# A change to a kernel

A Trainium2 kernel in raw Bass. Each change is traced through the code before it is run; then its result is given, and at the end why.

## The inputs

From the reference program:

~~~python
kernel_name = 'mk_xattn_ffn_d2_seqx_r4_0da4d4'
~~~

The reference program's inputs, by name, type and shape:

~~~text
x: float32 [16, 112, 256]
ctx_1024: float32 [16, 375, 256]
L0_xattn_Wqkv: float32 [256, 768]
L0_xattn_bqkv: float32 [768]
L0_xattn_Wqkv_aux: float32 [256, 768]
L0_xattn_bqkv_aux: float32 [768]
L0_xattn_Wo: float32 [256, 256]
L0_xattn_bo: float32 [256]
L0_xattn_g: float32 [16]
L0_ffn_W1: float32 [8, 256, 512]
L0_ffn_b1: float32 [8, 512]
L0_ffn_W2: float32 [8, 512, 256]
L0_ffn_b2: float32 [8, 256]
L0_ffn_Wr: float32 [256, 8]
L0_ffn_br: float32 [8]
L1_xattn_Wk: float32 [256, 256]
L1_xattn_Wv: float32 [256, 256]
L1_xattn_bv: float32 [256]
L1_xattn_Wq: float32 [256, 256]
L1_xattn_bq: float32 [256]
L1_xattn_Wo: float32 [256, 256]
L1_xattn_bo: float32 [256]
L1_ffn_Wg: float32 [256, 16]
L1_ffn_w1: float32 [16, 256, 1024]
L1_ffn_w2: float32 [16, 1024, 256]
~~~

## The kernel

This version passes the check below. Parts that the changes do not touch are left out, as marked.

~~~python
import math
from contextlib import ExitStack
import concourse.bass as bass
from concourse import mybir
F32 = mybir.dt.float32
BF16 = mybir.dt.bfloat16
I32 = mybir.dt.int32
ALU = mybir.AluOpType
ACT = mybir.ActivationFunctionType
AX = mybir.AxisListType.X
B, T, D = 16, 112, 256
S = 375
# ... lines 13 to 23 left out
P = 128
E0, F0 = 8, 512
ROW_TILES = B * T // P
TILES = ROW_TILES + E0 - 1
# ... lines 28 to 30 left out
REGION = N + P
ROW0 = D + 1
# ... lines 33 to 41 left out
class Item:
    def __init__(self, i, c, n, unroll=2):
        self.i, self.c, self.n, self.unroll = i, c, n, unroll
        self.parity = c % 2
        self.quarter = c % 4
        self.third = c % 3
    def __sub__(self, k):
        return Item(self.i, self.c - k, self.n, self.unroll)
    def __add__(self, k):
        return Item(self.i, self.c + k, self.n, self.unroll)
    def number(self, per=1):
        return per * self.c if isinstance(self.i, int) else self.i * (self.unroll * per) + per * self.c
    def count(self, per=1, plus=0):
        const = per * self.c + plus
        assert const > (0 if self.looped() else -1)
        return const if isinstance(self.i, int) else self.i * (self.unroll * per) + const
    def looped(self):
        return not isinstance(self.i, int)
    def turn(self, per=16, plus=0, of=2):
        const = per * (self.c // of) + plus
        assert const > (0 if self.looped() else -1)
        return const if isinstance(self.i, int) else self.i * (self.unroll // of * per) + const
    def at(self):
        return bass.ds(self.number(), 1)
    def rows(self, size):
        return bass.ds(self.number(size), size)
    def real(self):
        return self.looped() or 0 <= self.c < self.n
def steps(engine, step, n, first, last, end, unroll=2):
# ... lines 71 to 85 left out
def program(nc, a, out):
    with ExitStack() as ctx:
# ... lines 88 to 91 left out
        def sem(name):
            handle = nc.alloc_semaphore(name=name)
            if g.phase_sems is not None:
                g.phase_sems.append(handle)
            return handle
# ... lines 97 to 106 left out
        g.sb, g.sem, g.dram = sb, sem, dram
        g.psum = ctx.enter_context(nc.psum_tensor("psum", [P, 8, 512], F32))
        g.bank = [g.psum[:, k, :] for k in range(8)]
        g.xs = sb("xs", [T, B, D])
        g.ident = sb("ident", [P, P])
# ... lines 112 to 115 left out
        g.sorted0 = dram("sorted0", (E0 * REGION + P, ROW0))
# ... lines 117 to 139 left out
            g.w1 = sb("w1", [P, E0, 2, F0], F32, layer0)
# ... lines 141 to 146 left out
def ffn0_views(g):
# ... lines 148 to 150 left out
    last = g.stacks[:, 0, :]
    at = 0
# ... lines 153 to 162 left out
def attention0(nc, a, g_):
    sem, dram, psum, bank, xs, ident, ident16 = g_.sem, g_.dram, g_.psum, g_.bank, g_.xs, g_.ident, g_.ident16
    neg_half, eps = g_.neg_half, g_.eps
    with ExitStack() as phase:
# ... lines 167 to 233 left out
        def _(sp):
# ... lines 235 to 247 left out
            def load_expert(e):
                to_1 = g_.w1[:, e.at(), :, :].rearrange("p o k f -> p (o k) f")
                sp.dma_start(to_1, a["L0_ffn_W1"][e.at()].rearrange("o (k p) f -> p (o k) f", p=P)).then_inc(g_.s_w0, 16)
# ... lines 251 to 257 left out
            def step(b):
                if (b + 1).real():
                    if not isinstance(b.i, int) or b.c >= 1:
                        sp.wait_ge(s["ct_mm"], b.count())
                        sp.sem_inc(s["sp_turns"], 1)
# ... lines 263 to 265 left out
                if b.real():
# ... lines 267 to 276 left out
                    sp.sem_inc(s["sp_turns"], 1)
# ... lines 278 to 282 left out
                if b.c == FIRST + E0:
                    sp.wait_ge(r.own["emptied"], 2)
                    sp.dma_start(g_.sorted0[E0 * REGION:E0 * REGION + P, :], g_.empty[:, :]).then_inc(g_.s_zero, 16)
# ... lines 286 to 316 left out
        def _(pool):
# ... lines 318 to 324 left out
            pool.memset(ident[:, :], 0.0).then_inc(s["consts"], 1)
# ... lines 326 to 346 left out
            def step(b):
# ... lines 348 to 355 left out
                if b.real():
                    for k, (rest, parts, need) in enumerate(((q_rest, q_parts, 5), (k_rest, k_parts, 6))):
                        pool.wait_ge(s["rest_done"], b.count(6, need))
                        pool.sem_inc(s["pool_turns"], 1)
# ... lines 360 to 368 left out
        def _(act):
# ... lines 370 to 379 left out
            def load_rest():
                act.dma_start(r.w[:, :, :], a["L0_ffn_Wr"].rearrange("(k p) e -> p k e", p=P)).then_inc(r.own["loaded"], 16)
                act.dma_start(r.bias[:, :], a["L0_ffn_br"].rearrange("(o e) -> o e", o=1).broadcast_to((T, E0))).then_inc(r.own["loaded"], 16)
# ... lines 383 to 391 left out
            def high_k(b, h):
                nc.scalar.activation(k_parts[b.parity][:, 0, h, 0:S], bank[(0, 3)[h]][:, 0:S], ACT.Identity,
                                     bias=bias_t[:, h, 2:3]).then_inc(s["high_done"], 1)
            def step(b):
# ... lines 396 to 408 left out
                if b.real():
# ... lines 410 to 414 left out
                    if (b - 2).real():
                        act.wait_ge(s_spill[b.parity], (b - 2).turn(16, 16))
# ... lines 417 to 420 left out
                if (b - 2).real():
                    n = b - 2
                    act.wait_ge(s["mt_mm"], n.count(1, 1))
                    if (b - 3).real():
                        act.wait_ge(s_mr[(b - 3).parity], (b - 3).turn(16, 16))
# ... lines 426 to 442 left out
                if b.real():
                    if (b - 2).real():
                        act.wait_ge(s_stack[(b - 2).third], (b - 2).turn(192, 192, 3))
# ... lines 446 to 450 left out
                    for h in range(2):
                        for o, high in enumerate((k_parts[b.parity][:, 0, h, S:KV], q_parts[b.parity][:, 0, h, :])):
                            nc.scalar.activation(high, bank[2][:, (2 * h + o) * T:(2 * h + o + 1) * T],
                                                 ACT.Identity, bias=bias_t[:, h, 1 - o:2 - o]).then_inc(s["high_done"], 1)
# ... lines 455 to 465 left out
        def _(dve):
            def ln(b):
# ... lines 468 to 472 left out
                dve.sem_inc(s["dve_turns"], 1)
# ... lines 474 to 510 left out
            def normalise(n, u):
# ... lines 512 to 514 left out
                dve.sem_inc(s["dve_turns"], 1)
# ... lines 516 to 592 left out
        def _(pe):
# ... lines 594 to 607 left out
            def turn(n, u):
                pe.wait_ge(s["pv_out"], n.count(2, u + 1))
                for g in range(2):
                    for o in range(2):
                        k = 2 * g + o
                        last = nc.tensor.transpose(bank[6 + u][0:T, k * P:(k + 1) * P], pv[u][:, g, o, :], ident[:, :])
                last.then_inc(s["turned_mm"], 1)
            def turn_back(n, u):
                pe.wait_ge(s["mixed_made"], n.count(2, u + 1))
                nc.tensor.transpose(bank[6 + u][:, 0:T], mixed_rows[:, u, :], ident[0:T, 0:T]).then_inc(s["mixed_mm"], 1)
            def max_scores(n, k):
                if k == 0:
                    pe.wait_ge(s_stack[n.third], n.turn(192, 192, 3))
# ... lines 621 to 672 left out
            def step(b):
                if (b - 3).real():
# ... lines 675 to 679 left out
                    pe.wait_ge(s_mr[n.parity], n.turn(16, 16))
# ... lines 681 to 694 left out
                if b.real():
# ... lines 696 to 699 left out
                    pe.wait_ge(s_ctx[b.parity], b.turn(32, 32))
                    turn_context(b, 1)
                if (b - 4).real():
                    if (b - 3).real():
                        pe.wait_ge(s["exp_done"], (b - 3).count(16, 15))
                    r.turn(pe, b - 4, ident)
                if (b - 3).real():
                    values(b - 3, 15)
                if b.real():
# ... lines 709 to 713 left out
                    for h in range(2):
                        last = nc.tensor.transpose(bank[0][:, h * T:(h + 1) * T], xn[b.parity][:, h * P:(h + 1) * P], ident[0:T, 0:T])
# ... lines 716 to 723 left out
                if (b - 3).real():
                    turn(b - 3, 0)
                    turn(b - 3, 1)
# ... lines 727 to 750 left out
                if b.real():
# ... lines 752 to 755 left out
                    if not b.looped() and b.c == 0:
# ... lines 757 to 780 left out
def batch_routing(nc, g, phase, experts, region, tag, scores, scored, counts, acc):
# ... lines 782 to 785 left out
    r.down = sb("down", [T, experts])
    r.before = sb("before", [T, T], BF16)
# ... lines 788 to 797 left out
    r.place_i = [sb(f"place_i{p}", [T, 1], I32) for p in range(2)]
    s = {n: g.sem(f"{tag}_{n}") for n in "made steps chosen started counted placed placing over pool_turns".split()}
    scattered = [g.sem(f"{tag}_scattered{p}") for p in range(2)]
    r.s, r.scattered = s, scattered
    CHOICE, PLACING = 4, 3
    def constants(pool):
        nc.gpsimd.iota(r.number[:, :], [[T, B]], base=0, channel_multiplier=1,
                       allow_small_or_imprecise_dtypes=True).then_inc(s["made"], 1)
        nc.gpsimd.iota(r.down[:, :], [[-1, experts]], base=experts, channel_multiplier=0,
                       allow_small_or_imprecise_dtypes=True).then_inc(s["made"], 1)
        nc.gpsimd.memset(r.ones[:, :], 1.0).then_inc(s["made"], 1)
        nc.gpsimd.memset(r.before[:, :], 1.0).then_inc(s["made"], 1)
        pool.wait_ge(s["made"], 4)
        nc.gpsimd.affine_select(out=r.before[:, :], in_=r.before[:, :], compare_op=ALU.is_gt, fill=0.0, base=0,
                                pattern=[[1, T]], channel_multiplier=-1).then_inc(s["made"], 1)
        nc.gpsimd.memset(acc[0][:, :], 0.0).then_inc(s["made"], 1)
        pool.wait_ge(s["made"], 6)
    def choose(dve, n, bias=None):
        if not n.looped() and n.c == 0:
            dve.wait_ge(s["made"], 6)
        dve.wait_ge(scored, n.count(1, 1))
        if bias is None:
            nc.vector.tensor_copy(r.logits[:, :], scores(n)).then_inc(s["steps"], 1)
        else:
            nc.vector.tensor_tensor(r.logits[:, :], scores(n), bias, ALU.add).then_inc(s["steps"], 1)
# ... lines 823 to 825 left out
        nc.vector.scalar_tensor_tensor(out=r.cand[:, :], in0=r.logits[:, :], scalar=r.best[:, :], in1=r.down[:, :],
# ... lines 827 to 830 left out
        nc.vector.tensor_scalar(r.onehot[:, :], r.down[:, :], r.first[:, :], None, ALU.is_equal).then_inc(s["chosen"], 1)
        nc.vector.tensor_scalar(r.start[:, :], r.first[:, :], -float(region), float(experts * region), ALU.mult, ALU.add).then_inc(s["started"], 1)
    def count(pe, n):
        pe.wait_ge(s["chosen"], n.count(1, 1))
        if (n - 1).real():
            pe.wait_ge(s["placing"], (n - 1).count(PLACING, 2))
        nc.tensor.matmul(counts, r.before[:, :], r.onehot[:, :], start=True, stop=False)
        nc.tensor.matmul(counts, r.ones[:, :], acc[n.parity][:, :], start=False, stop=True).then_inc(s["counted"], 1)
# ... lines 839 to 853 left out
    def scatter(pool, n, rows, to, places):
        pool.wait_ge(s["placed"], n.count(1, 1))
        pool.sem_inc(s["pool_turns"], 1)
        pool.indirect_dma_start(out=to, out_offset=bass.IndirectOffsetOnAxis(r.place_i[n.parity][:, 0:1], 0),
# ... lines 858 to 862 left out
    r.constants, r.choose, r.count, r.place_rows, r.place_done = constants, choose, count, place_rows, place_done
# ... lines 864 to 867 left out
def router0(nc, g, phase, turn_bank, count_bank):
    def sb(name, shape, dt=F32):
        return g.sb(f"r0_{name}", shape, dt, phase)
    s = {n: g.sem(f"r0_{n}") for n in "loaded emptied stats mv eps rstd normed turned xt scored dve_turns".split()}
# ... lines 872 to 874 left out
    r.bias = sb("bias", [T, E0])
# ... lines 876 to 878 left out
    r.rows = [sb(f"rows{p}", [T, ROW0]) for p in range(2)]
    r.xt = sb("xt", [P, 2, T])
    r.own = s
    acc, width = g.acc, ROW0
# ... lines 883 to 886 left out
    def stats(dve, n, xs, x_ready):
        dve.wait_ge(x_ready, n.count(1, 1))
        dve.sem_inc(s["dve_turns"], 1)
        nc.vector.bn_stats(r.stat[:, :], xs[:, n.at(), :].rearrange("t o d -> t (o d)")).then_inc(s["stats"], 1)
        dve.wait_ge(s["stats"], n.count(1, 1))
        dve.sem_inc(s["dve_turns"], 1)
# ... lines 893 to 898 left out
    def norm(dve, n, xs):
        dve.wait_ge(s["rstd"], n.count(1, 1))
        if (n - 2).real():
            dve.wait_ge(r.scattered[n.parity], (n - 2).turn(16, 16))
            dve.wait_ge(s["turned"], (n - 2).count(1, 1))
        nc.vector.tensor_scalar(r.rows[n.parity][:, 0:D], xs[:, n.at(), :].rearrange("t o d -> t (o d)"), r.mv[:, 0:1], r.deviation[:, 1:2],
                                ALU.subtract, ALU.mult).then_inc(s["normed"], 1)
        nc.vector.tensor_copy(r.rows[n.parity][:, width - 1:width], r.number[:, n.at()])
    def turn(pe, n, ident):
        pe.wait_ge(s["normed"], n.count(1, 1))
        for h in range(2):
            last = nc.tensor.transpose(turn_bank[:, h * T:(h + 1) * T], r.rows[n.parity][:, h * P:(h + 1) * P], ident[0:T, 0:T])
        last.then_inc(s["turned"], 1)
# ... lines 912 to 916 left out
    def score(pe, n):
        if not n.looped() and n.c == 0:
# ... lines 919 to 923 left out
    r.empty_rows, r.stats, r.rstd, r.norm, r.turn, r.copy_in, r.score = empty_rows, stats, rstd, norm, turn, copy_in, score
    return r
def ffn0(nc, a, g):
    bank = g.bank
    K2 = F0 // P
    with ExitStack() as phase:
        def sb(name, shape, dt=F32):
            return g.sb("f0_" + name, shape, dt, phase)
# ... lines 932 to 936 left out
        b1 = sb("b1", [P, E0, K2])
        ones = sb("ones", [T, 1], BF16)
        tile_no = sb("tile_no", [1, TILES])
        edges = sb("edges", [1, ROW_TILES])
        regions = sb("regions", [1, E0])
        nexts = sb("nexts", [1, E0])
        nexts_i = sb("nexts_i", [1, E0], I32)
        taken = sb("taken", [1, E0])
        over = sb("over", [1, E0, ROW_TILES])
        one_row = sb("one_row", [1, E0])
        tiles_of = sb("tiles_of", [1, E0])
        tiles_to = sb("tiles_to", [1, E0])
        passed = sb("passed", [1, TILES, E0])
        ends = sb("ends", [1, TILES, E0])
        owner = sb("owner", [1, TILES])
        start = sb("start", [1, TILES])
        local = sb("local", [1, TILES])
        inside = sb("inside", [1, TILES])
# ... lines 955 to 963 stand in the diff
                nc.gpsimd.iota(t[:, :], [[step, n]], base=0, channel_multiplier=0,
                               allow_small_or_imprecise_dtypes=True).then_inc(s["made"], 1)
            nc.gpsimd.memset(one_row[:, :], 1.0).then_inc(s["made"], 1)
            nc.gpsimd.memset(ones[:, :], 1.0).then_inc(s["made"], 1)
        def lay_out_pe(pe):
            pe.wait_ge(s["made"], 5)
            nc.tensor.matmul(bank[5][0:1, 0:E0], ones[:, :], g.acc[B % 2][:, :], start=True, stop=True).then_inc(s["summed"], 1)
            def product(to, left, right):
                for m in range(2):
                    for k in range(2):
                        last = nc.tensor.matmul(to[:, m * D:(m + 1) * D], left[:, k, m * P:(m + 1) * P], right[:, k, :],
                                                start=(k == 0), stop=(k == 1))
                return last
            pe.wait_ge(g.s_qk, 32)
            product(bank[1], weights["Wq"], weights["Wk"]).then_inc(s["setup_mm"], 1)
            pe.wait_ge(g.s_vo, 32)
            for k in range(2):
                for m in range(2):
                    last = nc.tensor.transpose(bank[0][:, k * D + m * P:k * D + (m + 1) * P], weights["Wo"][:, m, k * P:(k + 1) * P], g.ident[:, :])
            last.then_inc(s["setup_mm"], 1)
# ... lines 984 to 988 left out
            last.then_inc(s["setup_mm"], 1)
            pe.wait_ge(s["setup_copy"], 1)
            product(bank[2], weights["Wv"], wo_t).then_inc(s["setup_mm"], 1)
            pe.wait_ge(s["setup_copy"], 3)
            for k in range(2):
                last = nc.tensor.matmul(bank[4][0:T, 0:D], bv_wide[:, k, :], wo_t[:, k, :], start=(k == 0), stop=(k == 1))
            last.then_inc(s["setup_mm"], 1)
            pe.wait_ge(g.s_b1, 16)
            nc.tensor.transpose(bank[6][:, 0:E0 * K2], b1_rows[:, :], g.ident[0:E0 * K2, 0:E0 * K2]).then_inc(s["b1_mm"], 1)
            pe.wait_ge(s["step"], TABLE)
            pe.wait_ge(s["b1_made"], 1)
            pe.wait_ge(s["setup_copy"], SETUP)
            pe.wait_ge(s["row_made"], 1)
            pe.wait_ge(g.s_w2, 16 * E0)
        def pad(engine, experts):
            engine.wait_ge(s["nexts_ready"], 1)
            for e in experts:
                at = engine.value_load(nexts_i[0:1, e:e + 1], min_val=0, max_val=E0 * REGION - P)
                engine.dma_start(g.sorted0[bass.ds(at, P), :], g.empty[:, :]).then_inc(s["padded"], 16)
        def lay_out_sp(sp):
            pad(sp, range(0, E0 // 2))
            sp.wait_ge(s["padded"], 16 * E0)
            sp.wait_ge(s["step"], TABLE)
        def lay_out_act(act):
            pad(act, range(E0 // 2, E0))
            act.wait_ge(s["setup_mm"], 2)
            nc.scalar.copy(wo_t[:, :, :], bank[0][:, :].rearrange("p (k d) -> p k d", k=2)).then_inc(s["setup_copy"], 1)
            nc.scalar.copy(g.w_qk[:, :, :], bank[1][:, :].rearrange("p (k d) -> p k d", k=2)).then_inc(s["setup_copy"], 1)
            act.wait_ge(g.s_biases, 16 * 6)
            nc.scalar.copy(bv_wide[:, :, :], bv[:, :].rearrange("p (k o) -> p k o", o=1).broadcast_to((P, 2, T))).then_inc(s["setup_copy"], 1)
            act.wait_ge(s["setup_mm"], 4)
            nc.scalar.mul(g.u[:, :], bank[3][:, 0:2], D ** -0.5).then_inc(s["setup_copy"], 1)
            nc.scalar.copy(g.w_vo[:, :, :], bank[2][:, :].rearrange("p (k d) -> p k d", k=2)).then_inc(s["setup_copy"], 1)
            act.wait_ge(s["setup_copy"], SETUP)
            act.wait_ge(s["step"], TABLE)
            act.wait_ge(s["b1_made"], 1)
        def lay_out_dve(dve):
            step = s["step"]
            vec = nc.vector
            def wide(t, rows, to):
                pattern = "t (o e) -> t o e" if rows else "t (j o) -> t j o"
                return t[:, :].rearrange(pattern, o=1).broadcast_to(to)
            dve.wait_ge(s["made"], 5)
            dve.wait_ge(s["summed"], 1)
            vec.tensor_tensor(nexts[:, :], bank[5][0:1, 0:E0], regions[:, :], ALU.add).then_inc(step, 1)
            dve.wait_ge(step, 1)
            vec.tensor_copy(nexts_i[:, :], nexts[:, :]).then_inc(s["nexts_ready"], 1)
            vec.tensor_copy(taken[:, :], bank[5][0:1, 0:E0]).then_inc(step, 1)
            dve.wait_ge(step, 2)
            vec.tensor_tensor(over[:, :, :], wide(taken, False, (1, E0, ROW_TILES)), wide(edges, True, (1, E0, ROW_TILES)),
                              ALU.is_gt).then_inc(step, 1)
            dve.wait_ge(step, 3)
            vec.tensor_reduce(tiles_of[:, :], over[:, :, :], AX, ALU.add).then_inc(step, 1)
            dve.wait_ge(step, 4)
            vec.tensor_tensor_scan(tiles_to[:, :], one_row[:, :], tiles_of[:, :], 0.0, ALU.mult, ALU.add).then_inc(step, 1)
            dve.wait_ge(step, 5)
            vec.tensor_tensor(passed[:, :, :], wide(tiles_to, True, (1, TILES, E0)), wide(tile_no, False, (1, TILES, E0)),
                              ALU.is_le).then_inc(step, 1)
            dve.wait_ge(step, 6)
            vec.tensor_reduce(owner[:, :], passed[:, :, :], AX, ALU.add).then_inc(step, 1)
            vec.tensor_tensor(ends[:, :, :], passed[:, :, :], wide(tiles_to, True, (1, TILES, E0)), ALU.mult).then_inc(step, 1)
            dve.wait_ge(step, 8)
            vec.tensor_reduce(start[:, :], ends[:, :, :], AX, ALU.max).then_inc(step, 1)
            vec.tensor_scalar(inside[:, :], owner[:, :], float(E0), float(P), ALU.is_lt, ALU.mult).then_inc(step, 1)
            vec.tensor_scalar(owner_i[:, :], owner[:, :], float(E0 - 1), None, ALU.min).then_inc(step, 1)
            dve.wait_ge(step, 9)
            vec.tensor_tensor(local[:, :], tile_no[:, :], start[:, :], ALU.subtract).then_inc(step, 1)
            dve.wait_ge(step, 12)
            vec.tensor_tensor(local[:, :], local[:, :], inside[:, :], ALU.mult).then_inc(step, 1)
            dve.wait_ge(step, 13)
            vec.scalar_tensor_tensor(out=offset[:, :], in0=owner[:, :], scalar=float(REGION), in1=local[:, :],
                                     op0=ALU.mult, op1=ALU.add).then_inc(step, 1)
            dve.wait_ge(step, 14)
            vec.tensor_copy(offset_i[:, :], offset[:, :]).then_inc(step, 1)
            dve.wait_ge(step, 15)
            dve.wait_ge(s["b1_mm"], 1)
            vec.tensor_copy(b1[:, :, :], bank[6][:, 0:E0 * K2].rearrange("p (e f) -> p e f", e=E0)).then_inc(s["b1_made"], 1)
            dve.wait_ge(s["b1_made"], 1)
            dve.wait_ge(s["setup_mm"], 5)
            vec.tensor_tensor(g.row[:, :], bank[4][0:T, 0:D], g.row[:, :], ALU.add).then_inc(s["row_made"], 1)
            dve.wait_ge(s["row_made"], 1)
# ... lines 1070 to 1082 stand in the diff
            with block:
                @block.sync
# ... lines 1085 to 1106 stand in the diff
                            load_w(nc, sp, a, g, Item(0, j.c // 4, E1, 4), 1 + j.c // 2 % 2)
                    for c in range(end):
                        step(Item(0, c, TILES))
                    sp.wait_ge(g.s_zero, 16 * (1 + E1 * C1 // P))
                @block.gpsimd
# ... lines 1112 to 1125 stand in the diff
                            pool.indirect_dma_start(out=g.made0, out_offset=bass.IndirectOffsetOnAxis(index[n.quarter][:, 0:1], 0),
                                                    in_=y[n.parity][:, :], in_offset=None, bounds_check=N - 1,
                                                    oob_is_err=False).then_inc(s_out[n.parity], 16)
                    lay_out_pool(pool)
                    tile_steps(pool, step)
                    pool.wait_ge(s_out[0], 16 * ((TILES + 1) // 2))
                    pool.wait_ge(s_out[1], 16 * (TILES // 2))
                @block.scalar
                def _(act):
# ... lines 1135 to 1219 stand in the diff
    with ExitStack() as phase:
        def sb(name, shape, dt=F32):
            return g.sb("a1_" + name, shape, dt, phase)
        def pair(name, shape, dt=F32):
            return [sb(f"{name}{p}", shape, dt) for p in range(2)]
        def psem(name):
            return [g.sem(f"a1_{name}{p}") for p in range(2)]
        made = pair("made", [T, D])
        xn2, xn3 = pair("xn2", [T, D]), pair("xn3", [T, D])
        xt2, xt3 = pair("xt2", [P, 2, T]), pair("xt3", [P, 2, T])
        stats2, stats3 = sb("stats2", [T, 6]), sb("stats3", [T, 6])
        mv2, mv3 = sb("mv2", [T, 2]), sb("mv3", [T, 2])
        rstd2, rstd3 = sb("rstd2", [T, 2]), sb("rstd3", [T, 2])
        q = pair("q", [P, 2, T])
        ct = pair("ct", [P, 2, S])
        cin = pair("ctx", [KC, NC, D])
        w_qk, w_vo, u, row, wg = g.w_qk, g.w_vo, g.u, g.row, g.wg
        neg_max, total, inverse = pair("neg_max", [T, 1]), pair("total", [T, 1]), pair("inverse", [T, 1])
# ... lines 1238 to 1240 left out
        s = {n: g.sem("a1_" + n) for n in """x2 stats2 mv2 eps2 rstd2 xn2 xc t2 xt2 q_mm q scored maxed
            prob tp prob_t mix_mm mix out_mm inverse x3 stats3 mv3 eps3 rstd3 xn3 x3_stored rows shifted expd t3 xt3 logits_mm dve_turns sp_turns""".split()}
# ... lines 1243 to 1249 left out
        with block:
            @block.sync
            def _(sp):
                def load_cin(b):
                    src = a["ctx_1024"][b.at()].rearrange("o (c k) d -> k (o c) d", k=KC)
                    sp.dma_start(cin[b.parity][:, :, :], src).then_inc(s_cin[b.parity], 16)
                def load_made(b):
                    if (b - 2).real():
                        sp.wait_ge(s["x2"], (b - 2).count(1, 1))
                        sp.sem_inc(s["sp_turns"], 1)
                    sp.dma_start(made[b.parity][:, :], g.made0[b.rows(T), :]).then_inc(s_made[b.parity], 16)
                def load_ct(b):
                    sp.dma_start(ct[b.parity][:, :, :], g.ct_dram[b.at()].rearrange("o p k n -> p (o k) n")).then_inc(s_ct[b.parity], 16)
                load_made(Item(0, 0, B))
                def step(b):
                    if (b + 1).real():
                        load_made(b + 1)
                    if b.real():
                        if (b - 2).real():
                            sp.wait_ge(s["scored"], (b - 2).count(1, 1))
                            sp.sem_inc(s["sp_turns"], 1)
                        load_ct(b)
                    if (b - 1).real():
                        n = b - 1
                        if (n - 2).real():
                            sp.wait_ge(s["mix_mm"], (n - 2).count(1, 1))
                            sp.sem_inc(s["sp_turns"], 1)
                        load_cin(n)
                    if (b - 3).real():
                        sp.wait_ge(s["x3"], (b - 3).count(1, 1))
                        sp.sem_inc(s["sp_turns"], 1)
                        sp.dma_start(out[(b - 3).at()].rearrange("o t d -> t (o d)"), xs[:, (b - 3).at(), :].rearrange("t o d -> t (o d)")).then_inc(s["x3_stored"], 16)
# ... lines 1282 to 1289 left out
            def _(pool):
                def ahead(b):
                    rstd_of(pool, b, 2, mv2, rstd2)
                    pool.wait_ge(s["xn2"], b.count(1, 1))
                    stream = xs[:, b.at(), :].rearrange("t o d -> t (o d)")
                    nc.gpsimd.tensor_tensor(stream, stream, row[:, :], ALU.add).then_inc(s["xc"], 1)
                r.constants(pool)
                ahead(Item(0, 0, B))
# ... lines 1298 to 1307 left out
            def _(act):
                def step(b):
                    if b.real():
# ... lines 1311 to 1313 left out
                        nc.scalar.copy(xt2[b.parity][:, :, :], bank[2][:, 0:2 * T].rearrange("p (k t) -> p k t", k=2)).then_inc(s["xt2"], 1)
                    if (b - 1).real():
# ... lines 1316 to 1320 left out
                        nc.scalar.activation(prob[n.parity][:, :], bank[0][0:T, 0:S], ACT.Exp, bias=neg_max[n.parity][:, :],
# ... lines 1322 to 1328 left out
                    if b.real():
# ... lines 1330 to 1332 left out
                        for h in range(2):
                            nc.scalar.activation(q[b.parity][:, h, :], bank[6][:, h * T:(h + 1) * T], ACT.Identity,
                                                 bias=u[:, h:h + 1], scale=D ** -0.5).then_inc(s["q"], 1)
# ... lines 1336 to 1350 left out
                    if (b - 3).real():
                        n = b - 3
                        act.wait_ge(s["xn3"], n.count(1, 1))
                        if (n - 2).real():
                            act.wait_ge(r.scattered[n.parity], (n - 2).turn(16, 16))
                        nc.scalar.copy(rows[n.parity][:, 0:D], xn3[n.parity][:, :])
                        nc.scalar.copy(rows[n.parity][:, D:2 * D], xs[:, n.at(), :].rearrange("t o d -> t (o d)")).then_inc(s["rows"], 1)
                attention_steps(act, step)
            @block.vector
            def _(dve):
                def mean(b, k, stats, mv):
                    stream = xs[:, b.at(), :].rearrange("t o d -> t (o d)")
                    nc.vector.bn_stats(stats[:, :], stream).then_inc(s[f"stats{k}"], 1)
                    dve.wait_ge(s[f"stats{k}"], b.count(1, 1))
                    dve.sem_inc(s["dve_turns"], 1)
                    nc.vector.bn_aggr(mv[:, :], stats[:, :]).then_inc(s[f"mv{k}"], 1)
                def norm(b, k, mv, rstd, xn, t_done, row_done=None):
                    stream = xs[:, b.at(), :].rearrange("t o d -> t (o d)")
# ... lines 1369 to 1374 left out
                def add_made(b):
                    stream = xs[:, b.at(), :].rearrange("t o d -> t (o d)")
                    dve.wait_ge(s_made[b.parity], b.turn(16, 16))
                    nc.vector.tensor_tensor(stream, stream, made[b.parity][:, :], ALU.add).then_inc(s["x2"], 1)
                    dve.wait_ge(s["x2"], b.count(1, 1))
                    dve.sem_inc(s["dve_turns"], 1)
                    mean(b, 2, stats2, mv2)
                add_made(Item(0, 0, B))
                norm(Item(0, 0, B), 2, mv2, rstd2, xn2, s["t2"])
                def step(b):
# ... lines 1385 to 1400 left out
                    if (b - 2).real():
# ... lines 1402 to 1405 left out
                        stream = xs[:, n.at(), :].rearrange("t o d -> t (o d)")
# ... lines 1407 to 1409 left out
                        dve.sem_inc(s["dve_turns"], 1)
# ... lines 1411 to 1415 left out
                    if (b - 4).real():
# ... lines 1417 to 1421 left out
                        nc.vector.tensor_copy(rows[n.parity][:, 2 * D + 1:ROW1], r.number[:, n.at()])
# ... lines 1423 to 1427 left out
            def _(pe):
                def step(b):
                    if b.real():
                        pe.wait_ge(s["xn2"], b.count(1, 1))
                        if (b - 1).real():
                            pe.wait_ge(s["xt2"], (b - 1).count(1, 1))
                        for h in range(2):
                            last = nc.tensor.transpose(bank[2][:, h * T:(h + 1) * T], xn2[b.parity][:, h * P:(h + 1) * P], ident[0:T, 0:T])
                        last.then_inc(s["t2"], 1)
                    if (b - 1).real():
                        n = b - 1
                        pe.wait_ge(s_ct[n.parity], n.turn(16, 16))
# ... lines 1440 to 1445 left out
                    if (b - 2).real():
                        n = b - 2
                        pe.wait_ge(s_cin[n.parity], n.turn(16, 16))
# ... lines 1449 to 1456 left out
                    if b.real():
                        pe.wait_ge(s["xt2"], b.count(1, 1))
# ... lines 1459 to 1462 left out
                        for h in range(2):
                            for k in range(2):
                                last = nc.tensor.matmul(bank[6][:, h * T:(h + 1) * T], w_qk[:, k, h * P:(h + 1) * P], xt2[b.parity][:, k, :],
                                                        start=(k == 0), stop=(k == 1))
                        last.then_inc(s["q_mm"], 1)
                    if (b - 3).real():
# ... lines 1469 to 1472 left out
                        for h in range(2):
                            last = nc.tensor.transpose(bank[3][:, h * T:(h + 1) * T], xn3[n.parity][:, h * P:(h + 1) * P], ident[0:T, 0:T])
# ... lines 1475 to 1512 left out
def ffn1(nc, a, out, g):
    bank = g.bank
    KF = F1 // P
    out_rows = out.rearrange("b t d -> (b t) d")
    s = {n: g.sem("f1_" + n) for n in "x_mm x_copy up hid_a hid_v down down_copy index_ready sp_turns pool_turns".split()}
    s_in = [g.sem(f"f1_rows_loaded{p}") for p in range(2)]
    s_out = [g.sem(f"f1_rows_stored{p}") for p in range(2)]
    with ExitStack() as experts:
        def tb(name, shape, dt=F32):
            return [g.sb(f"e1_{name}{p}", shape, dt, experts) for p in range(2)]
        x_in = [g.sb(f"e1_x_in{k}", [C1, ROW1], F32, experts) for k in range(4)]
        index = [g.sb(f"e1_index{k}", [C1, 1], I32, experts) for k in range(4)]
        xt, hid, y = tb("xt", [P, 2, C1]), tb("hid", [P, KF, C1]), tb("y", [C1, D])
        block = nc.Block()
        with block:
            @block.sync
            def _(sp):
                def load(e):
                    if (e - 4).real():
                        sp.wait_ge(s["index_ready"], (e - 4).count(1, 1))
                        sp.sem_inc(s["sp_turns"], 1)
                        sp.wait_ge(s["down_copy"], (e - 4).count(1, 1))
                        sp.sem_inc(s["sp_turns"], 1)
                    sp.dma_start(x_in[e.quarter][:, :], g.sorted1[e.rows(C1), :]).then_inc(s_in[e.parity], 16)
                load(Item(0, 0, E1, 4))
                load(Item(0, 1, E1, 4))
                def step(e):
                    if (e + 2).real():
                        sp.wait_ge(s["x_mm"], e.count(1, 1))
                        sp.sem_inc(s["sp_turns"], 1)
                        load(e + 2)
                    if (e + 4).real():
                        sp.wait_ge(s["up"], e.count(2, 2))
                        sp.sem_inc(s["sp_turns"], 1)
                        load_w(nc, sp, a, g, e + 4, 1)
                    if (e - 1).real() and (e + 3).real():
                        sp.wait_ge(s["down"], (e - 1).count(1, 1))
                        sp.sem_inc(s["sp_turns"], 1)
# ... lines 1551 to 1553 left out
            def _(pool):
                def step(e):
                    if e.real():
                        pool.wait_ge(s_in[e.parity], e.turn(16, 16))
                        pool.sem_inc(s["pool_turns"], 1)
                        if (e - 4).real():
                            pool.wait_ge(s_out[e.parity], (e - 4).turn(16, 16))
                            pool.sem_inc(s["pool_turns"], 1)
                        nc.gpsimd.tensor_copy(index[e.quarter][:, :], x_in[e.quarter][:, ROW1 - 1:ROW1]).then_inc(s["index_ready"], 1)
                    if (e - 2).real():
                        n = e - 2
                        pool.wait_ge(s["index_ready"], n.count(1, 1))
                        pool.wait_ge(s["down_copy"], n.count(1, 1))
                        pool.sem_inc(s["pool_turns"], 1)
# ... lines 1568 to 1574 left out
            def _(act):
                def step(e):
                    if e.real():
                        act.wait_ge(s["x_mm"], e.count(1, 1))
                        if (e - 2).real():
                            act.wait_ge(s["up"], (e - 2).count(2, 2))
                        nc.scalar.copy(xt[e.parity][:, :, :], bank[4 + e.parity][:, 0:2 * C1].rearrange("p (k t) -> p k t", k=2)).then_inc(s["x_copy"], 1)
                    if (e - 1).real():
                        n = e - 1
                        act.wait_ge(s["up"], n.count(2, 1))
                        if (n - 2).real():
                            act.wait_ge(s["down"], (n - 2).count(1, 1))
                        nc.scalar.activation(hid[n.parity][:, 0:KF // 2, :], bank[2 * n.parity][:, 0:4 * C1].rearrange("p (f t) -> p f t", f=KF // 2),
                                             ACT.Relu).then_inc(s["hid_a"], 1)
                steps(act, step, E1, 3, E1 - 2, E1 + 1, 4)
            @block.vector
            def _(dve):
                def step(e):
                    if (e - 2).real():
                        n = e - 2
                        dve.wait_ge(s["down"], n.count(1, 1))
                        if (n - 2).real():
                            dve.wait_ge(s_out[n.parity], (n - 2).turn(16, 16))
                        rows = x_in[n.quarter]
                        nc.vector.scalar_tensor_tensor(out=y[n.parity][:, :], in0=bank[6 + n.parity][0:C1, 0:D], scalar=rows[:, 2 * D:2 * D + 1],
                                                       in1=rows[:, D:2 * D], op0=ALU.mult, op1=ALU.add).then_inc(s["down_copy"], 1)
                    if (e - 1).real():
                        n = e - 1
                        dve.wait_ge(s["up"], n.count(2, 2))
                        if (n - 2).real():
                            dve.wait_ge(s["down"], (n - 2).count(1, 1))
# ... lines 1606 to 1609 left out
            def _(pe):
                def transpose_in(e):
                    pe.wait_ge(s_in[e.parity], e.turn(16, 16))
                    if (e - 2).real():
                        pe.wait_ge(s["x_copy"], (e - 2).count(1, 1))
                    for h in range(2):
                        last = nc.tensor.transpose(bank[4 + e.parity][:, h * C1:(h + 1) * C1], x_in[e.quarter][:, h * P:(h + 1) * P], g.ident[0:C1, 0:C1])
                    last.then_inc(s["x_mm"], 1)
                transpose_in(Item(0, 0, E1, 4))
                def step(e):
                    if e.real():
                        pe.wait_ge(s["x_copy"], e.count(1, 1))
                        pe.wait_ge(g.s_ring1[e.quarter], e.turn(16, 16, 4))
# ... lines 1623 to 1625 left out
                        for f in range(KF):
# ... lines 1627 to 1629 left out
                            if f % 4 == 3:
                                last.then_inc(s["up"], 1)
                    if (e + 1).real():
                        transpose_in(e + 1)
                    if (e - 1).real():
                        n = e - 1
                        pe.wait_ge(g.s_ring2[n.quarter], n.turn(16, 16, 4))
                        pe.wait_ge(s["hid_a"], n.count(1, 1))
                        pe.wait_ge(s["hid_v"], n.count(1, 1))
                        if (n - 2).real():
                            pe.wait_ge(s["down_copy"], (n - 2).count(1, 1))
# ... lines 1641 to 1643 left out
                        last.then_inc(s["down"], 1)
# ... lines 1645 to 1658 left out
~~~

## The check

Each version is built for the chip and then run in the instruction-level simulator with its race detector on. The run must end, and the outputs must be finite and agree with the reference within bounds. A version can fail by a data race, a semaphore race, a deadlock, NaN or inf, wrong values, a read of memory that it has not written, or a refusal by the build. The simulator fills memory that was never written with NaN and refuses most reads of bytes that still belong to an earlier tile.

## Change 1, to the kernel above

~~~diff
--- before.py
+++ after.py
@@ -955,9 +955,9 @@
         offset = sb("offset", [1, TILES])
         owner_i = sb("owner_i", [1, TILES], I32)
         offset_i = sb("offset_i", [1, TILES], I32)
-        s = {n: g.sem("f0_" + n) for n in """b1_mm b1_made setup_mm setup_copy row_made made summed step nexts_ready padded x_mm x_copy up up_copy back back_copy down down_copy
+        s = {n: g.sem("f0_" + n) for n in """b1_mm b1_made setup_mm setup_copy row_made made summed step nexts_ready padded x_mm x_copy w1_taken up hid down down_copy
             index_ready sp_turns pool_turns""".split()}
-        s_in = [g.sem(f"f0_tile_loaded{p}") for p in range(2)]
+        s_in = [g.sem(f"f0_tile_loaded{k}") for k in range(4)]
         s_out = [g.sem(f"f0_tile_stored{p}") for p in range(2)]
         def lay_out_pool(pool):
             for t, step, n in ((tile_no, 1, TILES), (edges, P, ROW_TILES), (regions, REGION, E0)):
@@ -1070,13 +1070,15 @@
         with ExitStack() as tiles:
             def tb(name, shape, dt=F32):
                 return g.sb(name, shape, dt, tiles)
-            x_in = [tb(f"t0_in{p}", [P, ROW0]) for p in range(2)]
-            index = [tb(f"t0_index{p}", [P, 1], I32) for p in range(4)]
+            x_in = [tb(f"t0_in{k}", [P, ROW0]) for k in range(4)]
+            index = [tb(f"t0_index{k}", [P, 1], I32) for k in range(4)]
             xt2 = [tb(f"t0_xt{p}", [P, 2, P]) for p in range(2)]
-            up = [tb(f"t0_up{p}", [P, F0]) for p in range(2)]
+            w1_now = [tb(f"t0_w1_{p}", [P, 2, F0]) for p in range(2)]
             hid = [tb(f"t0_hid{p}", [P, K2, P]) for p in range(2)]
             y = [tb(f"t0_y{p}", [P, D]) for p in range(2)]
-            end = TILES + 2
+            end = TILES + 1
+            def up_bank(j, f):
+                return bank[4 * j.parity + f // 2]
             def tile_steps(engine, step):
                 steps(engine, step, TILES, 6, TILES - 3, end, 4)
             block = nc.Block()
@@ -1085,22 +1087,21 @@
                 def _(sp):
                     def load(j):
                         at = sp.value_load(offset_i[0:1, j.at()], min_val=0, max_val=E0 * REGION)
-                        if (j - 2).real():
-                            sp.wait_ge(s["x_mm"], (j - 2).count(1, 1))
+                        if (j - 4).real():
+                            sp.wait_ge(s["x_mm"], (j - 4).count(1, 1))
+                            sp.wait_ge(s["index_ready"], (j - 4).count(1, 1))
                             sp.sem_inc(s["sp_turns"], 1)
-                            sp.wait_ge(s["index_ready"], (j - 2).count(1, 1))
-                            sp.sem_inc(s["sp_turns"], 1)
-                        sp.dma_start(x_in[j.parity][:, :], g.sorted0[bass.ds(at, P), :]).then_inc(s_in[j.parity], 16)
+                        sp.dma_start(x_in[j.quarter][:, :], g.sorted0[bass.ds(at, P), :]).then_inc(s_in[j.quarter], 16)
                     lay_out_sp(sp)
-                    load(Item(0, 0, TILES))
-                    load(Item(0, 1, TILES))
+                    for c in range(4):
+                        load(Item(0, c, TILES))
                     def clear_places(part):
                         places = g.sorted1[part * P:(part + 1) * P, :].rearrange("p (h n) -> p h n", h=2)
                         empty = g.empty[:, :].rearrange("p (o n) -> p o n", o=1).broadcast_to((P, 2, ROW0))
                         sp.dma_start(places, empty).then_inc(g.s_zero, 16)
                     def step(j):
-                        if (j + 2).real():
-                            load(j + 2)
+                        if (j + 4).real():
+                            load(j + 4)
                         if CLEAR_FROM <= j.c < CLEAR_FROM + E1 * C1 // P:
                             clear_places(j.c - CLEAR_FROM)
                         if j.c % 2 == 1 and j.c < 16:
@@ -1112,14 +1113,14 @@
                 def _(pool):
                     def step(j):
                         if j.real():
-                            pool.wait_ge(s_in[j.parity], j.turn(16, 16))
+                            pool.wait_ge(s_in[j.quarter], j.turn(16, 16, 4))
                             pool.sem_inc(s["pool_turns"], 1)
                             if (j - 4).real():
                                 pool.wait_ge(s_out[j.parity], (j - 4).turn(16, 16))
                                 pool.sem_inc(s["pool_turns"], 1)
-                            nc.gpsimd.tensor_copy(index[j.quarter][:, :], x_in[j.parity][:, D:D + 1]).then_inc(s["index_ready"], 1)
-                        if (j - 2).real():
-                            n = j - 2
+                            nc.gpsimd.tensor_copy(index[j.quarter][:, :], x_in[j.quarter][:, D:D + 1]).then_inc(s["index_ready"], 1)
+                        if (j - 1).real():
+                            n = j - 1
                             pool.wait_ge(s["index_ready"], n.count(1, 1))
                             pool.wait_ge(s["down_copy"], n.count(1, 1))
                             pool.sem_inc(s["pool_turns"], 1)
@@ -1135,85 +1136,82 @@
                     def copy_in(j):
                         act.wait_ge(s["x_mm"], j.count(1, 1))
                         if (j - 2).real():
-                            act.wait_ge(s["up"], (j - 2).count(1, 1))
+                            act.wait_ge(s["up"], (j - 2).count(2, 2))
                         nc.scalar.copy(xt2[j.parity][:, :, :], bank[2 + j.parity][:, 0:2 * P].rearrange("p (k t) -> p k t", k=2)).then_inc(s["x_copy"], 1)
                     lay_out_act(act)
                     copy_in(Item(0, 0, TILES))
                     def step(j):
+                        if j.real():
+                            e = act.value_load(owner_i[0:1, j.at()], min_val=0, max_val=E0 - 1)
+                            if (j - 2).real():
+                                act.wait_ge(s["down"], (j - 2).count(1, 1))
+                            for f in range(K2):
+                                if f % 2 == 0:
+                                    act.wait_ge(s["up"], j.count(2, 1 + f // 2))
+                                bias = b1[:, bass.ds(e, 1), f:f + 1].rearrange("p o f -> p (o f)")
+                                nc.scalar.activation(hid[j.parity][:, f, :], up_bank(j, f)[:, f % 2 * P:(f % 2 + 1) * P], ACT.Relu,
+                                                     bias=bias).then_inc(s["hid"], 1)
                         if (j + 1).real():
                             copy_in(j + 1)
-                        if (j - 1).real():
-                            n = j - 1
-                            e = act.value_load(owner_i[0:1, n.at()], min_val=0, max_val=E0 - 1)
-                            act.wait_ge(s["back"], n.count(1, 1))
-                            if (n - 2).real():
-                                act.wait_ge(s["down"], (n - 2).count(1, 1))
-                            for f in range(K2):
-                                bias = b1[:, bass.ds(e, 1), f:f + 1].rearrange("p o f -> p (o f)")
-                                nc.scalar.activation(hid[n.parity][:, f, :], bank[4 + n.parity][:, f * P:(f + 1) * P], ACT.Relu,
-                                                     bias=bias).then_inc(s["back_copy"], 1)
                     tile_steps(act, step)
                 @block.vector
                 def _(dve):
+                    def take_weights(j):
+                        e = dve.value_load(owner_i[0:1, j.at()], min_val=0, max_val=E0 - 1)
+                        if (j - 2).real():
+                            dve.wait_ge(s["up"], (j - 2).count(2, 2))
+                        nc.vector.tensor_copy(w1_now[j.parity][:, :, :], g.w1[:, bass.ds(e, 1), :, :].rearrange("p o k f -> p (o k) f")).then_inc(s["w1_taken"], 1)
+                    lay_out_dve(dve)
+                    take_weights(Item(0, 0, TILES))
                     def step(j):
-                        if j.real():
-                            dve.wait_ge(s["up"], j.count(1, 1))
-                            if (j - 2).real():
-                                dve.wait_ge(s["back"], (j - 2).count(1, 1))
-                            nc.vector.tensor_copy(up[j.parity][:, :], bank[j.parity][:, :]).then_inc(s["up_copy"], 1)
-                        if not j.looped() and j.c == 2:
+                        if (j + 1).real():
+                            take_weights(j + 1)
+                        if not j.looped() and j.c == 1:
                             dve.wait_ge(g.s_b2, 16)
-                        if (j - 2).real():
-                            n = j - 2
+                        if (j - 1).real():
+                            n = j - 1
                             e = dve.value_load(owner_i[0:1, n.at()], min_val=0, max_val=E0 - 1)
                             dve.wait_ge(s["down"], n.count(1, 1))
                             if (n - 2).real():
                                 dve.wait_ge(s_out[n.parity], (n - 2).turn(16, 16))
                             nc.vector.tensor_tensor(y[n.parity][:, :], bank[6 + n.parity][:, 0:D],
                                                     b2[:, bass.ds(e, 1), :].rearrange("p o d -> p (o d)"), ALU.add).then_inc(s["down_copy"], 1)
-                    lay_out_dve(dve)
                     tile_steps(dve, step)
                 @block.tensor
                 def _(pe):
                     def transpose_in(j):
-                        pe.wait_ge(s_in[j.parity], j.turn(16, 16))
+                        pe.wait_ge(s_in[j.quarter], j.turn(16, 16, 4))
                         if (j - 2).real():
                             pe.wait_ge(s["x_copy"], (j - 2).count(1, 1))
                         for h in range(2):
-                            last = nc.tensor.transpose(bank[2 + j.parity][:, h * P:(h + 1) * P], x_in[j.parity][:, h * P:(h + 1) * P], g.ident[:, :])
+                            last = nc.tensor.transpose(bank[2 + j.parity][:, h * P:(h + 1) * P], x_in[j.quarter][:, h * P:(h + 1) * P], g.ident[:, :])
                         last.then_inc(s["x_mm"], 1)
                     lay_out_pe(pe)
                     transpose_in(Item(0, 0, TILES))
                     def step(j):
                         if j.real():
-                            e = pe.value_load(owner_i[0:1, j.at()], min_val=0, max_val=E0 - 1)
                             pe.wait_ge(s["x_copy"], j.count(1, 1))
+                            pe.wait_ge(s["w1_taken"], j.count(1, 1))
                             if (j - 2).real():
-                                pe.wait_ge(s["up_copy"], (j - 2).count(1, 1))
-                            for h in range(2):
-                                last = nc.tensor.matmul(bank[j.parity][:, :], xt2[j.parity][:, h, :],
-                                                        g.w1[:, bass.ds(e, 1), h, :].rearrange("p o f -> p (o f)"), start=(h == 0), stop=(h == 1))
-                            last.then_inc(s["up"], 1)
+                                pe.wait_ge(s["hid"], (j - 2).count(K2, K2))
+                            for f in range(K2):
+                                for k in range(2):
+                                    last = nc.tensor.matmul(up_bank(j, f)[:, f % 2 * P:(f % 2 + 1) * P], w1_now[j.parity][:, k, f * P:(f + 1) * P],
+                                                            xt2[j.parity][:, k, :], start=(k == 0), stop=(k == 1))
+                                if f % 2 == 1:
+                                    last.then_inc(s["up"], 1)
                         if (j + 1).real():
                             transpose_in(j + 1)
-                        if (j - 2).real():
-                            n = j - 2
+                        if (j - 1).real():
+                            n = j - 1
                             e = pe.value_load(owner_i[0:1, n.at()], min_val=0, max_val=E0 - 1)
-                            pe.wait_ge(s["back_copy"], n.count(K2, K2))
+                            pe.wait_ge(s["hid"], n.count(K2, K2))
                             if (n - 2).real():
                                 pe.wait_ge(s["down_copy"], (n - 2).count(1, 1))
                             for f in range(K2):
                                 last = nc.tensor.matmul(bank[6 + n.parity][:, 0:D], hid[n.parity][:, f, :],
                                                         w2[:, bass.ds(e, 1), f, :].rearrange("p o d -> p (o d)"), start=(f == 0), stop=(f == K2 - 1))
                             last.then_inc(s["down"], 1)
-                        if (j - 1).real():
-                            n = j - 1
-                            pe.wait_ge(s["up_copy"], n.count(1, 1))
-                            if (n - 2).real():
-                                pe.wait_ge(s["back_copy"], (n - 2).count(K2, K2))
-                            for f in range(K2):
-                                last = nc.tensor.transpose(bank[4 + n.parity][:, f * P:(f + 1) * P], up[n.parity][:, f * P:(f + 1) * P], g.ident[:, :])
-                            last.then_inc(s["back"], 1)
                     tile_steps(pe, step)
 def attention1(nc, a, out, g):
     bank, xs, ident = g.bank, g.xs, g.ident
~~~

### Trace

1. Hunks in order.
 - Semaphores: `up_copy`, `back`, `back_copy` go; `w1_taken`, `hid` come; `s_in` becomes four, by quarter.
 - Tiles: `x_in` 2 to 4, `up` pair removed, `w1_now` pair [128, 2, 512] added, `end` = `TILES + 1`, `up_bank` = banks 0, 1 or 4, 5.
 - SP: loads run four ahead, with waits on tile j-4.
 - Pool: index copy from `x_in[j.quarter]`, scatter of tile j-1 instead of j-2.
 - ACT: bias and Relu for tile j straight from `up_bank`, then `copy_in(j + 1)`.
 - DVE: `take_weights` copies one expert's W1 into `w1_now`; the down add is for j-1; `lay_out_dve` moves ahead of `def step`.
 - PE: the first product is made already transposed, the transposes back are gone, down is for j-1.

2. Trip counts. ROW_TILES = 16·112/128 = 14, so TILES = 21 and `end` = 22. SP runs `for c in range(end)` with plain integers, so `(j + 4).real()` stops at j = 16, load 20. Could a looped item load tile 21? Only SP loads, and it is never looped. The other engines use `tile_steps` with 6 and 18. The body of `steps` is left out, but the furthest lookahead there is j+1. The final step 21 handles n = 20, so the shorter `end` drops no tile.

3. Clearing on SP: `CLEAR_FROM <= j.c < CLEAR_FROM + E1 * C1 // P` must end by 22, where 23 was enough before, otherwise the wait on `g.s_zero` starves. `CLEAR_FROM`, `E1` and `C1` are in lines left out, so this stays undecided.

4. `x_in` slots. Loads 0 to 3 fill slots 0 to 3. Load 4 waits `x_mm` ≥ 1 and `index_ready` ≥ 1; the transpose and the pool copy are the only readers. Load 20 waits 17 on both. For `s_in[quarter]`, tile 9 waits `turn(16, 16, 4)` = 48 on semaphore 1, after tiles 1 and 5. Can two loads be in flight on one semaphore? Load j+4 is issued only after both consumers of j have passed their waits, so no. In the loop `unroll // of` = 1, giving 16 per iteration, which is right. The dropped `sem_inc` on `sp_turns` has no printed waiter.

5. Pool. At step j the index copy waits `s_out[j.parity]` for j-4, but scatter j-2, on the same semaphore, has now already been issued at step j-1. Could increments of j-2 fill that wait? At j = 6 the threshold is `(2).turn(16, 16)` = 32, and scatter 4 is issued at step 5. Scatter 4 waits `down_copy` ≥ 5, and DVE makes that only after `dve.wait_ge(s_out[n.parity], (n - 2).turn(16, 16))` with n = 4, which is 32. So tile 2's full 16 had arrived before scatter 4 started. The Trainium skill page on DMA bandwidth and descriptors warns about sharing a semaphore between DMAs in flight; here they never overlap. The last waits are 16·11 and 16·10, matching 11 even and 10 odd tiles.

6. Index slots: index[2] is rewritten at j = 6, after scatter 2 completed by the same wait. `y[0]` for tile 6 is written after scatter 4 completed. Both close.

7. `w1_now`. `take_weights(j)` waits `up` ≥ 2(j-2)+2, after both banks of j-2. For j = 2 that is 2, for j = 20 it is 38. PE waits `w1_taken` ≥ j+1 before reading. The source `g.w1[:, ds(e,1), :, :]` becomes [128, 2, 512], the same shape as the destination, both fp32 SBUF, legal for `tensor_copy` on the Vector engine. DVE's read of `owner_i` follows `dve.wait_ge(step, 15)`, and `owner_i` is one of the three increments before 12. Fine.

8. Who orders the W1 loads (`g_.s_w0`) before DVE, a new reader? No wait on `s_w0` is printed. If it sits in PE's lines 984 to 988, the third `setup_mm` increment follows it and DVE waits `setup_mm` ≥ 5. The end of attention0's SP program is also left out. The printed remainder of `lay_out_pe` has no such wait, so the old PE reader relied on one of those places too. A wait in the PE gap reaches DVE through that count; if it lies in the earlier phase, the hand-over between phases is not printed. Some risk remains.

9. PE first product. `lhsT` is `w1_now[:, k, f*P:(f+1)*P]`, [128 inputs, 128 hidden]; `rhs` is xt2[:, k, :], [128 inputs, 128 rows]. The result is hidden by rows, exactly the layout of `hid[:, f, :]`, and `b1[:, e, f]` is a per-partition bias. W1 is loaded as `(k p)`, matching the transposed halves. Values agree.

10. Accumulation. f = 0 runs k = 0, 1 to its end before f = 1 starts in the other 128 columns of the bank. The PSUM page says a start clears written bits of the bank, not data, so the finished f = 0 result stays. No group is open at that time.

11. Bank collisions. Tile 0: f = 0, 1 in bank 0, then `up` = 1; f = 2, 3 in bank 1, then `up` = 2. ACT reads bank 0 after 1 and bank 1 after 2, while PE is in a different bank. Tile 1 uses banks 4, 5. Tile 2 rewrites bank 0 after `hid` ≥ 4, all four activations of tile 0. The TensorE page states matmuls complete in program order, so one increment per bank covers both f. Banks 2, 3 and 6, 7 stay with the transposes and down. A DVE read of bank 6 waits `down`; its rewrite waits `down_copy`.

12. Setup banks. Bank 5 is read by DVE up to step 2, bank 4 for `g.row`, bank 6 for b1, banks 0 to 3 by ACT. PE waits `step` TABLE, `row_made`, `b1_made` and `setup_copy` SETUP before the tile work. Closed.

13. ACT. hid[parity] is written after `down` ≥ j-1, the product of j-2. `copy_in(j + 1)` overwrites xt2 after `up` ≥ 2(j-1)+2, when tile j-1 has used it. `copy_in(0)` precedes step 0.

14. Deadlock. In PE step j, up needs x_copy(j) (ACT step j-1), w1_taken(j) (DVE step j-1, before its down wait) and hid(j-2). Transpose j+1 needs x_copy(j-1). Down j-1 needs hid(j-1) from ACT step j-1, which needs only up(j-1) and down(j-3). DVE step j takes weights j+1 on up(j-1), then waits down(j-1) from PE step j. Pool step j ends with down_copy(j-1). SP load j+4 needs index_ready(j). Every edge points to earlier work. At j = 0 all distant waits are skipped; at 21 only n = 20 remains.

15. `g.s_b2` is now waited at j = 1, just before b2's first read for n = 0. `first` = 6 leaves step 1 outside the loop. `w2` is covered by `pe.wait_ge(g.s_w2, 16 * E0)`.

16. Space: x_in adds 2·1028 = 2056, `up` frees 4096, `w1_now` takes 8192, so net 6152 bytes per partition. The total cannot be formed from the printed lines.

17. Weighing. No printed line gives a fault. The riskiest new access is DVE's write of `w1_now` against PE's reads, closed by `dve.wait_ge(s["up"], (j - 2).count(2, 2))` and `pe.wait_ge(s["w1_taken"], j.count(1, 1))`. What remains open is space, the position of `CLEAR_FROM`, and the unprinted W1 load wait. The forecast is that the version passes.

Verdict before the run: it passes the check (chance of passing: 83 in 100).

### Result

The version passed the check. It also gave the right result on a Trainium2 chip.

## Why change 1 passed

A near version failed with a data race:

~~~text
PsumBankConflict: PSUM bank conflict (core 0): Activation READ(psum) and the earlier PE WRITE(psum) both use PSUM bank 0, partitions 0-31, and nothing orders them: the earlier instruction is PE instruction #3092 and engine Activation is only synchronized with PE instructions through #3086.
Prior Instruction I-10111 :  PE Matmult out=[dt.float32@psum_set+384:[[4096, 128], [1, 128]]] in=[dt.float32@t0_xt0_set+128:[[256, 128], [1, 128]], dt.float32@t0_w1_0_set+896:[[1024, 128], [1, 128]]] start_tensor_calc=False stop_tensor_calc=True tile_size=(128, 128) tile_position=(0, 0)  update:S[f0_up]++1
[cut]
~~~

From that version to this one (the hunks that bear on the fault; 2 others are left out):

~~~diff
--- before.py
+++ after.py
@@ -1078,4 +1078,6 @@
             y = [tb(f"t0_y{p}", [P, D]) for p in range(2)]
             end = TILES + 1
+            def up_bank(j, f):
+                return bank[4 * j.parity + f // 2]
             def tile_steps(engine, step):
                 steps(engine, step, TILES, 6, TILES - 3, end, 4)
@@ -1145,7 +1147,8 @@
                                 act.wait_ge(s["down"], (j - 2).count(1, 1))
                             for f in range(K2):
-                                act.wait_ge(s["up"], j.count(K2, f + 1))
+                                if f % 2 == 0:
+                                    act.wait_ge(s["up"], j.count(2, 1 + f // 2))
                                 bias = b1[:, bass.ds(e, 1), f:f + 1].rearrange("p o f -> p (o f)")
-                                nc.scalar.activation(hid[j.parity][:, f, :], bank[j.parity][:, f * P:(f + 1) * P], ACT.Relu,
+                                nc.scalar.activation(hid[j.parity][:, f, :], up_bank(j, f)[:, f % 2 * P:(f % 2 + 1) * P], ACT.Relu,
                                                      bias=bias).then_inc(s["hid"], 1)
                         if (j + 1).real():
@@ -1194,7 +1197,8 @@
                             for f in range(K2):
                                 for k in range(2):
-                                    last = nc.tensor.matmul(bank[j.parity][:, f * P:(f + 1) * P], w1_now[j.parity][:, k, f * P:(f + 1) * P],
+                                    last = nc.tensor.matmul(up_bank(j, f)[:, f % 2 * P:(f % 2 + 1) * P], w1_now[j.parity][:, k, f * P:(f + 1) * P],
                                                             xt2[j.parity][:, k, :], start=(k == 0), stop=(k == 1))
-                                last.then_inc(s["up"], 1)
+                                if f % 2 == 1:
+                                    last.then_inc(s["up"], 1)
                         if (j + 1).real():
                             transpose_in(j + 1)
~~~

The easiest place to break is the overlap of PE's first product with ACT's Relu reads of the same tile. `up_bank(j, f)` returns `bank[4 * j.parity + f // 2]`. PE fills f = 0 and 1 in one bank and increments `up` once, after f = 1, then moves to the other bank. ACT waits `j.count(2, 1 + f // 2)`, so it enters a bank only when PE has finished both products there. For the reuse two tiles later, PE waits `hid` at `(j - 2).count(K2, K2)`.

The near version kept all four products in `bank[j.parity]`, incremented `up` after every f, and let ACT read at `j.count(K2, f + 1)`. Its message names a PE write at `psum_set+384` with weights at `t0_w1_0_set+896`, which is 512 + 384: f = 3, k = 1, in bank 0. ACT was synchronized only through #3086, six instructions before #3092. With eight matmuls per tile, that is likely the last one of f = 0, so the read is likely that of f = 0.

The columns differ, yet the bank is shared. The deciding rule is in the Trainium skill's PSUM page and in the message: two engines must be ordered per bank and 32-partition quadrant, not per address.

The trace in hindsight. The forecast was right. Step 11 decided it: it placed tile 0 in banks 0 and 1, tile 1 in banks 4 and 5, and paired each bank with its `up` count. Step 17 named `w1_now` as the riskiest access instead, but its two waits do hold. Steps 3, 8 and 16 left `CLEAR_FROM`, the wait on `s_w0` and the space total open because lines are left out. The pass settles that the build has room, that the clears do not starve the wait on `g.s_zero`, and that the check found no race on the W1 loads. The order that covers those loads is still not printed.

To carry over. To carry over: when an engine starts to read parts of a product while PE still computes the rest, check that the finished parts and the ones being written lie in different PSUM banks (or at least in different 32-partition quadrants), and that the semaphore increment the reader waits for comes after the last write to its bank and quadrant.
